# Source-list construction: one PSUM bank per list tile, with the node's tile part and in-tile part stored separately and added later

A Trainium2 kernel in raw Bass, reviewed for correctness before it was run.

## The reference

~~~python
import numpy as np
import jax
import jax.numpy as jnp
def _softmax(x, axis=-1):
    return jax.nn.softmax(x, axis=axis)
def _gelu(x):
    return jax.nn.gelu(x, approximate=True)
def _silu(x):
    return jax.nn.silu(x)
def _sigmoid(x):
    return jax.nn.sigmoid(x)
def _layernorm(x, axis=-1, eps=1e-05):
    m = jnp.mean(x, axis=axis, keepdims=True)
    v = jnp.var(x, axis=axis, keepdims=True)
    return (x - m) / jnp.sqrt(v + eps)
def _scatter_add(tgt, idx, src, axis=0):
    return tgt.at[idx].add(src)
def _segment_sum(src, seg, n):
    return jax.ops.segment_sum(src, seg, n)
kernel_name = 'mk_adj_resnorm_d2_adj_r2_1547cb'
def setup_inputs(seed: int=0):
    np.random.seed(seed)
    _w = jnp.asarray
    def _rec_inputs():
        import jax
        import jax.numpy as jnp
        _gk = jax.random.key(seed)
        x = -0.0004776 + 1.001 * jax.random.normal(jax.random.fold_in(_gk, 1), (4096, 512), jnp.float32)
        _w = (1.0 + jnp.arange(4096, dtype=jnp.float32)) ** (-0.5)
        _w = _w / _w.mean()
        _pij = jnp.clip(0.00195312 * _w[:, None] * _w[None, :], 0.0, 1.0)
        _a = jax.random.uniform(jax.random.fold_in(_gk, 2), (4096, 4096)) < _pij
        _a = jnp.logical_or(_a, jnp.eye(4096, dtype=bool))
        _af = _a.astype(jnp.float32)
        adj = _af
        return (x, adj)
    x, adj = _rec_inputs()
    def _L0_gnn_setup():
        import jax, jax.numpy as jnp
        import numpy as np
        N, H, E, HEADS = (1500, 512, 10000, 8)
        DK = H // HEADS
        key = jax.random.key(seed)
        k1, k2, k3, k4 = jax.random.split(key, 4)
        inst_feature = jax.random.normal(k1, (N, H), dtype=jnp.float32)
        rel_pair_index = jax.random.randint(k2, (E, 2), 0, N, dtype=jnp.int64)
        agg = jnp.zeros((N, N), dtype=jnp.float32)
        agg = agg.at[rel_pair_index[:, 0], rel_pair_index[:, 1]].set(1.0)
        agg = agg.at[jnp.arange(N), jnp.arange(N)].set(1.0)
        std = float(np.sqrt(2.0 / (H + DK)))
        Wq = jax.random.normal(k3, (H, H), dtype=jnp.float32) * std
        Wk = jax.random.normal(k4, (H, H), dtype=jnp.float32) * std
        bq = jnp.zeros((H,), dtype=jnp.float32)
        bk = jnp.zeros((H,), dtype=jnp.float32)
        return {'inst_feature': inst_feature, 'aggregator_matrix': agg, 'rel_pair_index': rel_pair_index, 'Wq': Wq, 'bq': bq, 'Wk': Wk, 'bk': bk}
    _L0_gnn_all = _L0_gnn_setup()
    _L0_gnn_in = {k: v for k, v in _L0_gnn_all.items() if k in ('rel_pair_index', 'Wq', 'bq', 'Wk', 'bk')}
    del _L0_gnn_all
    def _L1_gnn_setup():
        import jax, jax.numpy as jnp
        import numpy as np
        ALPHA = 0.2
        NEG = -9000000000000000.0
        N, NFEAT, NHID, NHEADS = (2048, 512, 64, 8)
        EMB = NHID * NHEADS
        key = jax.random.key(seed)
        ks = jax.random.split(key, 16)
        x = jax.random.normal(ks[0], (N, NFEAT), dtype=jnp.float32)
        adj = (jax.random.uniform(ks[1], (N, N)) < 0.01).astype(jnp.float32)
        adj = jnp.maximum(adj, jnp.eye(N, dtype=jnp.float32))
        s = 0.05
        W = jax.random.normal(ks[2], (NHEADS, NFEAT, NHID), dtype=jnp.float32) * s
        a1 = jax.random.normal(ks[3], (NHEADS, NHID), dtype=jnp.float32) * s
        a2 = jax.random.normal(ks[4], (NHEADS, NHID), dtype=jnp.float32) * s
        W1 = jax.random.normal(ks[5], (EMB // 2, EMB), dtype=jnp.float32) * s
        b1 = jnp.zeros((EMB // 2,), dtype=jnp.float32)
        W2 = jax.random.normal(ks[6], (NFEAT // 4, EMB // 2), dtype=jnp.float32) * s
        b2 = jnp.zeros((NFEAT // 4,), dtype=jnp.float32)
        W3 = jax.random.normal(ks[7], (NFEAT // 2, NFEAT // 4), dtype=jnp.float32) * s
        b3 = jnp.zeros((NFEAT // 2,), dtype=jnp.float32)
        W4 = jax.random.normal(ks[8], (NFEAT, NFEAT // 2), dtype=jnp.float32) * s
        b4 = jnp.zeros((NFEAT,), dtype=jnp.float32)
        return {'x': x, 'adj': adj, 'W': W, 'a1': a1, 'a2': a2, 'W1': W1, 'b1': b1, 'W2': W2, 'b2': b2, 'W3': W3, 'b3': b3, 'W4': W4, 'b4': b4}
    _L1_gnn_all = _L1_gnn_setup()
    _L1_gnn_in = {k: v for k, v in _L1_gnn_all.items() if k in ('W', 'a1', 'a2', 'W1', 'b1', 'W2', 'b2', 'W3', 'b3', 'W4', 'b4')}
    del _L1_gnn_all
    return {'x': x, 'adj': adj, 'L0_gnn_rel_pair_index': _L0_gnn_in['rel_pair_index'], 'L0_gnn_Wq': _L0_gnn_in['Wq'], 'L0_gnn_bq': _L0_gnn_in['bq'], 'L0_gnn_Wk': _L0_gnn_in['Wk'], 'L0_gnn_bk': _L0_gnn_in['bk'], 'L1_gnn_W': _L1_gnn_in['W'], 'L1_gnn_a1': _L1_gnn_in['a1'], 'L1_gnn_a2': _L1_gnn_in['a2'], 'L1_gnn_W1': _L1_gnn_in['W1'], 'L1_gnn_b1': _L1_gnn_in['b1'], 'L1_gnn_W2': _L1_gnn_in['W2'], 'L1_gnn_b2': _L1_gnn_in['b2'], 'L1_gnn_W3': _L1_gnn_in['W3'], 'L1_gnn_b3': _L1_gnn_in['b3'], 'L1_gnn_W4': _L1_gnn_in['W4'], 'L1_gnn_b4': _L1_gnn_in['b4']}
def reference(x, adj, L0_gnn_rel_pair_index, L0_gnn_Wq, L0_gnn_bq, L0_gnn_Wk, L0_gnn_bk, L1_gnn_W, L1_gnn_a1, L1_gnn_a2, L1_gnn_W1, L1_gnn_b1, L1_gnn_W2, L1_gnn_b2, L1_gnn_W3, L1_gnn_b3, L1_gnn_W4, L1_gnn_b4):
    import jax
    import jax.numpy as jnp
    def _L0_gnn_ref(inst_feature, aggregator_matrix, rel_pair_index, Wq, bq, Wk, bk):
        import jax, jax.numpy as jnp
        import numpy as np
        N, H, E, HEADS = (1500, 512, 10000, 8)
        DK = H // HEADS
        n = inst_feature.shape[0]
        sub = rel_pair_index[:, 0]
        obj = rel_pair_index[:, 1]
        q = (inst_feature[sub] @ Wq.T + bq).reshape(-1, HEADS, DK)
        k = (inst_feature[obj] @ Wk.T + bk).reshape(-1, HEADS, DK)
        att = ((q * k).sum(-1) / np.sqrt(DK)).T.astype(inst_feature.dtype)
        scores = jnp.zeros((HEADS, n, n), dtype=inst_feature.dtype)
        scores = scores.at[:, sub, obj].set(att)
        mask = (1.0 - aggregator_matrix).astype(bool)
        scores = jnp.where(mask[None], -jnp.inf, scores)
        di = jnp.arange(n)
        scores = scores.at[:, di, di].set(1e-07)
        attn = jax.nn.softmax(scores, axis=2)
        aggregator_factor = attn.sum(axis=0) / HEADS
        return aggregator_factor @ inst_feature
    def _L1_gnn_ref(x, adj, W, a1, a2, W1, b1, W2, b2, W3, b3, W4, b4):
        import jax, jax.numpy as jnp
        import numpy as np
        ALPHA = 0.2
        NEG = -9000000000000000.0
        N, NFEAT, NHID, NHEADS = (2048, 512, 64, 8)
        EMB = NHID * NHEADS
        Wh = jnp.einsum('nf,hfd->hnd', x, W)
        e_src = jnp.einsum('hnd,hd->hn', Wh, a1)
        e_dst = jnp.einsum('hnd,hd->hn', Wh, a2)
        e = jax.nn.leaky_relu(e_src[:, :, None] + e_dst[:, None, :], ALPHA)
        e = jnp.where(adj[None] > 0, e, NEG)
        att = jax.nn.softmax(e, axis=-1)
        h = jnp.einsum('hnm,hmd->hnd', att, Wh)
        h = jax.nn.elu(h)
        enc = jnp.transpose(h, (1, 0, 2)).reshape(x.shape[0], -1)
        out = jax.nn.relu(enc @ W1.T + b1)
        out = jax.nn.relu(out @ W2.T + b2)
        out = jax.nn.relu(out @ W3.T + b3)
        out = out @ W4.T + b4
        return out
    x = _layernorm(x + _L0_gnn_ref(x, adj, L0_gnn_rel_pair_index, L0_gnn_Wq, L0_gnn_bq, L0_gnn_Wk, L0_gnn_bk), axis=-1)
    x = _layernorm(x + _L1_gnn_ref(x, adj, L1_gnn_W, L1_gnn_a1, L1_gnn_a2, L1_gnn_W1, L1_gnn_b1, L1_gnn_W2, L1_gnn_b2, L1_gnn_W3, L1_gnn_b3, L1_gnn_W4, L1_gnn_b4), axis=-1)
    return x
_drawn_inputs = setup_inputs
def setup_inputs(seed=0):
    import zlib
    import numpy as np
    out = dict(_drawn_inputs(seed))
    spreads = {'L0_gnn_bq': (0.0, 2.0),
     'L0_gnn_bk': (0.0, 2.0),
     'L1_gnn_b1': (0.0, 0.674),
     'L1_gnn_b2': (0.0, 0.353),
     'L1_gnn_b3': (0.0, 0.1),
     'L1_gnn_b4': (0.0, 0.1)}
    factors = {'L0_gnn_Wq': 102.411, 'L0_gnn_Wk': 98.79, 'L1_gnn_a1': 22.992, 'L1_gnn_a2': 4.095}
    for name, (base, spread) in spreads.items():
        noise = np.random.default_rng([zlib.crc32(name.encode()), seed]).standard_normal(out[name].shape)
        drawn = base * np.exp(spread * noise) if base else spread * noise
        out[name] = jnp.asarray(drawn.astype(out[name].dtype))
    for name, factor in factors.items():
        out[name] = (out[name] * factor).astype(out[name].dtype)
    return out
~~~

## The kernel before

This version passed the check below.

Parts that the change does not touch are left out, as marked.

~~~python
import concourse.bass as bass
from concourse import mybir
from contextlib import ExitStack
P = 128
N, F, H, DH = 4096, 512, 8, 64
NT, KF = N // P, F // P
RP, RC = 125, 80
RT = -(-RP * RC // P)
LIST = (RT + 1) * P
SEC, SECS = 512, N // 512
DS, NS = 256, N // 256
GT = 4
MG = 3
ROW = H * (DH + 1) + H
CH = 4
PIECES = NT // CH
SR = 32
CR = 16
DIAG, EPS = 1e-7, 1e-5
SHIFT = 34.0
BIG = 1.0e30
OFF = 16384.0
M1, M2, M3 = 256, 128, 256
f32, f16, i32, u8 = mybir.dt.float32, mybir.dt.float16, mybir.dt.int32, mybir.dt.uint8
ALU = mybir.AluOpType
ACT = mybir.ActivationFunctionType
AX = mybir.AxisListType.X
# ... lines 28 to 36 left out
def stage(nc, ctx, of):
# ... lines 38 to 42 left out
    def sb(name, shape, dt=f32):
        return ctx.enter_context(nc.sbuf_tensor(f"{of}_{name}", shape, dt))
    def ps(name, shape):
        return ctx.enter_context(nc.psum_tensor(f"{of}_{name}", shape, f32))
    def sem(name):
        sems.append(nc.alloc_semaphore(f"{of}_{name}"))
# ... lines 49 to 52 left out
def make_kept(nc, ctx):
    k = Kept()
    def sb(name, shape, dt=f32):
        return ctx.enter_context(nc.sbuf_tensor(name, shape, dt))
    def dram(name, shape, dt=f32):
        return nc.dram_tensor(name, shape, dt, kind="Internal").ap()
# ... lines 59 to 70 left out
    k.rows_st = ctx.enter_context(nc.semaphore("rows_st"))
# ... lines 72 to 83 left out
def split_features(nc, k, ins, xs):
    with ExitStack() as ctx:
# ... lines 86 to 95 left out
        w_in, const_in = sem("w_in"), sem("const_in")
        dve_step, own_ready, max_ready = sem("dve_step"), sem("own_ready"), sem("max_ready")
        scale_ready, high_ready, split_done = sem("scale_ready"), sem("high_ready"), sem("split_done")
        block = ctx.enter_context(nc.Block())
# ... lines 100 to 111 left out
        def _(dve):
            step = Chain(dve, dve_step)
            nc.vector.memset(k.ones[:, :], 1.0)
            dve.wait_ge(w_in, 48)
# ... lines 116 to 123 left out
            for i in range(PIECES):
                dve.wait_ge(x_in[i], 16)
                last = nc.vector.tensor_reduce(part_max[:, i:i + 1],
                                               x_sb[:, CH * i:CH * (i + 1), :].rearrange("p t f -> p (t f)"),
                                               AX, ALU.max, apply_absolute_value=True)
            step.then(last)
            nc.vector.tensor_reduce(own_max[:, :], part_max[:, :], AX, ALU.max).then_inc(own_ready, 1)
# ... lines 131 to 134 left out
            step.then(nc.vector.tensor_scalar(k.scale[:, 0:1].bitcast(i32), exponent[:, :],
                                              -1.0, float(268 << 23), ALU.mult, ALU.add))
            nc.vector.tensor_scalar(k.scale[:, 1:2].bitcast(i32), exponent[:, :],
                                    float(-(14 << 23)), None, ALU.add).then_inc(scale_ready, 1)
            dve.wait_ge(scale_ready, 1)
            for i in range(PIECES):
# ... lines 141 to 157 left out
def neighbour_sums(nc, k, ins, xs, key_row):
    with ExitStack() as ctx:
        sb, ps, sem = stage(nc, ctx, "sums")
        R = 4
# ... lines 162 to 188 left out
        consts, fills, pairs_ld = sem("consts"), sem("fills"), sem("pairs_ld")
        pool_step, gate, dve_step, keys_ready, sp_gate = sem("pool_step"), sem("gate"), sem("dve_step"), sem("keys_ready"), sem("sp_gate")
        flag_ld, tot_st, tot_ld, list_st, row_ld = (sem("flag_ld"), sem("tot_st"), sem("tot_ld"),
                                                    sem("list_st"), sem("row_ld"))
# ... lines 193 to 238 left out
        def _(pe):
            pe.sem_inc(sums_done, R)
            pe.wait_ge(consts, 1)
            with pe.Fori(0, SECS) as s:
                pe.wait_ge(agg_ready, s + 1)
                for c in range(PIECES):
                    pe.wait_ge(cast_done, s * PIECES + c + 1 + R)
                    for q in range(CH):
                        j = CH * c + q
                        for i in range(4):
# ... lines 249 to 252 left out
                            last = nc.tensor.matmul(ps_deg[:, i:i + 1], block_t, one16[:, :],
                                                    start=(j == 0 and i == 0), stop=(j == NT - 1),
                                                    skip_group_check=True)
                    last.then_inc(sums_done, 1)
        @block.vector
        def _(dve):
# ... lines 259 to 264 left out
            nc.vector.memset(rows0[:, :, H:SR], 0.0).then_inc(consts, 1)
            step = Chain(dve, dve_step)
            dve.wait_ge(pairs_ld, 16)
            nc.vector.tensor_copy(sub[:, :], pairs[:, :, 0])
            step.then(nc.vector.tensor_copy(obj[:, :], pairs[:, :, 1]))
            nc.vector.tensor_tensor(apart[:, :], sub[:, :], obj[:, :], ALU.not_equal)
            step.then(nc.vector.scalar_tensor_tensor(key[:, :], obj[:, :], float(N), sub[:, :], ALU.mult, ALU.add))
            nc.vector.tensor_copy(key_i[:, :], key[:, :]).then_inc(keys_ready, 1)
            with dve.Fori(0, SECS) as s:
# ... lines 274 to 374 left out
def relation_scores(nc, k, ins, key_row, att_all, weight_all):
    with ExitStack() as ctx:
# ... lines 377 to 380 left out
        key_col = sb("key_col", [P, 1])
        hit = sb("hit", [P, LIST], mybir.dt.bfloat16)
        times, share = sb("times", [P, 1]), sb("share", [P, 1])
        diag, same = sb("diag", [P, P]), sb("same", [P, P])
# ... lines 385 to 403 left out
        drop_ready, ex_ready, terms_ready, sums_ready, new_ready = (sem("drop_ready"), sem("ex_ready"),
                                                                    sem("terms_ready"), sem("sums_ready"),
                                                                    sem("new_ready"))
        dve_step, gate, blanks = sem("dve_step"), sem("gate"), sem("blanks")
        LINKS = 24
        block = ctx.enter_context(nc.Block())
# ... lines 410 to 423 left out
        def _(dve):
# ... lines 425 to 427 left out
            def tile(t):
                step = Chain(dve, dve_step, t * LINKS)
                dve.wait_ge(key_ld, 16 * (t + 1))
                decode_tile(nc, dve, step, key_col, got)
                nc.vector.tensor_scalar(diag[:, :], k.ident[:, :], got.seg[:, 0:1], None,
                                        ALU.mult).then_inc(diag_ready, 1)
                step.then(nc.vector.tensor_scalar(hit[:, :], key_row[:, :], key_col[:, 0:1], 0.0,
                                                  ALU.is_equal, ALU.add, accum_out=times[:, :]))
                step.then(nc.vector.tensor_scalar(times[:, :], times[:, :], 1.0, None, ALU.max))
                step.then(nc.vector.reciprocal(share[:, :], times[:, :]))
# ... lines 438 to 473 left out
        def _(pe):
            pe.wait_ge(w_ld, 64)
            n = pe.value_load(k.nlist[0:1, 0:1], min_val=0, max_val=RP * RC)
            def tile(t):
                pe.wait_ge(diag_ready, t + 1)
                nc.tensor.matmul(ps_seg[:, 0:P], k.ones[:, :], diag[:, :], start=True,
                                 stop=True).then_inc(seg_ready, 1)
                pe.wait_ge(gath_ld, 48 * (t + 1))
                for x_rows, turned_ps in ((x_sub, ps_xs), (x_obj, ps_xo)):
# ... lines 483 to 487 left out
                for xt, wt, out, b in ((xt_sub, wq, ps_q, 0), (xt_obj, wk, ps_k, 1)):
                    for f in range(KF):
                        nc.tensor.matmul(out[:, :], xt[:, P * f:P * (f + 1)], wt[:, f, :], start=(f == 0),
                                         stop=False)
                    last = nc.tensor.matmul(out[:, :], k.ones[0:1, :], bqk[0:1, b, :], start=False, stop=True)
                last.then_inc(qk_ready, 1)
                pe.wait_ge(attd_ready, t + 1)
                for b in range(2):
                    last = nc.tensor.matmul(ps_att[:, b, :], k.ones[:, :],
                                            att_diag[:, 4 * b:4 * (b + 1), :].rearrange("p h f -> p (h f)"),
                                            start=True, stop=True)
                last.then_inc(att_spread, 1)
                pe.wait_ge(terms_ready, t + 1)
                nc.tensor.matmul(ps_seg[:, P:P + H + 1], same[:, :], terms[:, :], start=True,
                                 stop=True).then_inc(sums_ready, 1)
            listed_tiles(pe, n, tile)
        @block.scalar
# ... lines 505 to 535 left out
def node_coefficients(nc, k, ins, c_all, cx_all):
    with ExitStack() as ctx:
# ... lines 538 to 547 left out
        st_ld, loop_ld, rows_st = sem("st_ld"), sem("loop_ld"), sem("rows_st")
        dve_step, ex_ready, bias_ready, rows_ready = sem("dve_step"), sem("ex_ready"), sem("bias_ready"), sem("rows_ready")
        block = ctx.enter_context(nc.Block())
        @block.sync
        def _(sp):
# ... lines 553 to 556 left out
            sp.dma_start(k.empty_d.rearrange("(t p) o -> p (t o)", p=P), empty[:, :],
                         allow_slow_non_contiguous=True).then_inc(rows_st, 16)
            sp.wait_ge(rows_st, 32)
        @block.scalar
# ... lines 561 to 567 left out
        def _(dve):
            step = Chain(dve, dve_step)
            nc.vector.memset(diag_bias[:, :], DIAG).then_inc(bias_ready, 1)
            nc.vector.tensor_scalar(empty[:, :], k.deg[:, :], 0.0, None, ALU.is_equal)
# ... lines 572 to 579 left out
            step.then(nc.vector.tensor_tensor(z[:, :, :], z[:, :, :], stats[:, :, H:2 * H], ALU.add))
            step.then(nc.vector.tensor_scalar(z[:, :, :], z[:, :, :], float(H), None, ALU.mult))
            step.then(nc.vector.reciprocal(rows[:, :, H:2 * H], z[:, :, :]))
            nc.vector.tensor_copy(rows[:, :, 0:H], stats[:, :, 0:H]).then_inc(rows_ready, 1)
# ... lines 584 to 590 left out
def relation_values(nc, k, ins, att_all, weight_all):
    with ExitStack() as ctx:
# ... lines 593 to 607 left out
        value_ready, val_summed, new_ready = sem("value_ready"), sem("val_summed"), sem("new_ready")
        dve_step, gate = sem("dve_step"), sem("gate")
        LINKS = 16
        block = ctx.enter_context(nc.Block())
# ... lines 612 to 620 left out
        def _(dve):
            n = dve.value_load(k.nlist[0:1, 0:1], min_val=0, max_val=RP * RC)
            def tile(t):
                step = Chain(dve, dve_step, t * LINKS)
                dve.wait_ge(key_ld, 16 * (t + 1))
                decode_tile(nc, dve, step, key_col, got)
# ... lines 627 to 648 left out
        def _(pe):
            n = pe.value_load(k.nlist[0:1, 0:1], min_val=0, max_val=RP * RC)
            def tile(t):
                pe.wait_ge(diag_ready, t + 1)
                nc.tensor.matmul(ps_seg[:, 0:P], k.ones[:, :], diag[:, :], start=True,
                                 stop=True).then_inc(seg_ready, 1)
                pe.wait_ge(value_ready, t + 1)
                nc.tensor.matmul(ps_val[:, :], same[:, :], value[:, :], start=True,
                                 stop=True).then_inc(val_summed, 1)
            listed_tiles(pe, n, tile)
        @block.scalar
# ... lines 660 to 677 left out
                gp.sem_inc(gate, 1)
                gp.indirect_dma_start(k.rel_d, bass.IndirectOffsetOnAxis(ap=first_i[:, 0:1], axis=0), rel_new[:, :],
                                      None, bounds_check=N - 1, oob_is_err=False).then_inc(new_st, 16)
                gp.wait_ge(new_st, 16 * (t + 1))
                gp.sem_inc(tile_done, 1)
            listed_tiles(gp, n, tile)
def source_index(nc, k, ins, ls):
    with ExitStack() as ctx:
        sb, ps, sem = stage(nc, ctx, "index")
        upto = sb("upto", [P, P], f16)
        cum = sb("cum", [NT, NS, P])
        cnt, cnt16 = sb("cnt", [NT, NS]), sb("cnt16", [NT, NS], f16)
        excl = sb("excl", [NT, NS])
        one16 = sb("one16", [NT, P], f16)
        slot_i, row_i, sec_i = sb("slot_i", [P, NT], i32), sb("row_i", [NT, N], i32), sb("sec_i", [P, NS], i32)
        total = sb("total", [P, NS])
        span = sb("span", [P, 2, NS])
        groups_i = sb("groups_i", [P, NS], i32)
        groups_f = sb("groups_f", [P, NS])
        ps_cum, ps_cnt = ps("ps_cum", [P, NS * P]), ps("ps_cnt", [P, 2, F])
        up_ready, cum_ps, cnt_ready, cnt_ps, sum_ready, diff_ps = (
            sem("up_ready"), sem("cum_ps"), sem("cnt_ready"), sem("cnt_ps"), sem("sum_ready"), sem("diff_ps"))
        iotas, dve_step, const_ld = sem("iotas"), sem("dve_step"), sem("const_ld")
        block = ctx.enter_context(nc.Block())
        @block.gpsimd
        def _(gp):
            nc.gpsimd.iota(slot_i[:, :], [[P, NT]], base=0, channel_multiplier=1)
            nc.gpsimd.iota(row_i[:, :], [[1, N]], base=0, channel_multiplier=0)
            nc.gpsimd.iota(sec_i[:, :], [[1, NS]], base=0, channel_multiplier=0).then_inc(iotas, 1)
        @block.sync
        def _(sp):
            sp.dma_start(ls.differ[:, :], ins["differ"]).then_inc(const_ld, 16)
            sp.dma_start(ls.tile_step[:, :], ins["tile_step"]).then_inc(const_ld, 16)
            sp.wait_ge(const_ld, 32)
        @block.tensor
        def _(pe):
            pe.wait_ge(up_ready, 1)
            for s in range(NS):
                last = nc.tensor.matmul(ps_cum[0:NT, P * s:P * (s + 1)], k.marks[:, s, :], upto[:, :],
                                        start=True, stop=True)
            last.then_inc(cum_ps, 1)
            pe.wait_ge(cnt_ready, 1)
            nc.tensor.matmul(ps_cnt[0:NT, 0, 0:NS], upto[0:NT, 0:NT], cnt16[:, :], start=True, stop=True)
            nc.tensor.matmul(ps_cnt[:, 1, 0:NS], one16[:, :], cnt16[:, :], start=True, stop=True).then_inc(cnt_ps, 1)
            pe.wait_ge(sum_ready, 1)
            pe.wait_ge(const_ld, 32)
            for a in range(4):
                last = nc.tensor.matmul(ps_cum[0:NT + 1, F * a:F * (a + 1)], ls.differ[:, 0:NT + 1],
                                        cum[:, 4 * a:4 * (a + 1), :].rearrange("t s p -> t (s p)"),
                                        start=True, stop=True)
            last.then_inc(diff_ps, 1)
        @block.vector
        def _(dve):
            step = Chain(dve, dve_step)
            nc.vector.memset(one16[:, :], 1.0)
            nc.vector.memset(ls.node[:, :, :], float(N))
            nc.vector.tensor_scalar(upto[:, :], k.before[:, :], -1.0, 1.0, ALU.mult, ALU.add).then_inc(up_ready, 1)
            dve.wait_ge(iotas, 1)
            nc.vector.tensor_copy(ls.slot[:, :], slot_i[:, :])
            nc.vector.tensor_copy(ls.slot_row[:, :], row_i[:, :])
            nc.vector.tensor_copy(ls.sec_no[:, :], sec_i[:, :])
            dve.wait_ge(cum_ps, 1)
            sums = ps_cum[0:NT, :].rearrange("t (s p) -> t s p", p=P)
            nc.vector.tensor_copy(cnt16[:, :], sums[:, :, P - 1]).then_inc(cnt_ready, 1)
            step.then(nc.vector.tensor_copy(cnt[:, :], sums[:, :, P - 1]))
            dve.wait_ge(cnt_ps, 1)
            step.then(nc.vector.tensor_tensor(excl[:, :], ps_cnt[0:NT, 0, 0:NS], cnt[:, :], ALU.subtract))
            nc.vector.tensor_scalar(ls.lead[:, :], excl[:, :], -1.0, 0.5, ALU.mult, ALU.add)
            nc.vector.tensor_tensor(cum[:, :, :], sums, excl[:, :].unsqueeze(2).broadcast_to([NT, NS, P]),
                                    ALU.add).then_inc(sum_ready, 1)
            step.then(nc.vector.tensor_scalar(groups_i[:, :], ps_cnt[:, 1, 0:NS], float(GT * P - 1), None, ALU.add))
            step.then(nc.vector.tensor_single_scalar(groups_i[:, :], groups_i[:, :], (GT * P).bit_length() - 1,
                                                     ALU.arith_shift_right))
            step.then(nc.vector.tensor_scalar(groups_f[:, :], groups_i[:, :], float(MG), None, ALU.max))
            nc.vector.tensor_copy(k.groups[:, :], groups_f[:, :])
            step.then(nc.vector.tensor_copy(span[:, 0, :], groups_f[:, :]))
            src, dist = 0, 1
            while dist < NS:
                nc.vector.tensor_copy(span[:, 1 - src, 0:dist], span[:, src, 0:dist])
                step.then(nc.vector.tensor_tensor(span[:, 1 - src, dist:NS], span[:, src, dist:NS],
                                                  span[:, src, 0:NS - dist], ALU.add))
                src, dist = 1 - src, 2 * dist
            nc.vector.tensor_tensor(k.first[:, :], span[:, src, :], groups_f[:, :], ALU.subtract)
            dve.wait_ge(diff_ps, 1)
            nc.vector.tensor_copy(ls.steps[:, :, 0:P], ps_cum[0:NT + 1, :].rearrange("t (s p) -> t s p", p=P))
            dve.wait_ge(const_ld, 32)
            nc.vector.tensor_copy(ls.steps[:, :, P], ls.tile_step[:, :].broadcast_to([NT + 1, NS]))
def section_groups(eng, k, s, group):
    n = eng.value_load(k.groups[0:1, bass.ds(s, 1)], min_val=MG, max_val=NT // GT)
    first = eng.value_load(k.first[0:1, bass.ds(s, 1)], min_val=0, max_val=(NS - 1) * NT // GT)
    for q in range(MG):
        group(q, first + q)
    with eng.If(n > MG):
        with eng.Fori(MG, NT // GT) as q:
            with eng.If(n > q):
                group(q, first + q)
def source_lists(nc, k, ls):
    with ExitStack() as ctx:
        sb, ps, sem = stage(nc, ctx, "list")
        W = GT * P // 2
        begun = sb("begun", [NT + 1, 2, W])
        hit = sb("hit", [P, 2, P])
        found = sb("found", [P, 2, GT // 2])
        ps_row = [ps(f"ps_row{b}", [P, GT // 2, P + 1]) for b in range(2)]
        begun_ready, chosen, counted = sem("begun_ready"), sem("chosen"), sem("counted")
        ones_ready, dve_step, gate = sem("ones_ready"), sem("dve_step"), sem("gate")
        block = ctx.enter_context(nc.Block())
        @block.sync
        def _(sp):
            sp.wait_ge(k.rows_st, 16 * PIECES)
        @block.scalar
        def _(act):
            with act.Fori(0, NS) as s:
                def begin(q, g):
                    for b in range(2):
                        act.wait_ge(chosen, 2 * g + b + 1)
                        act.sem_inc(gate, 1)
                        nc.scalar.activation(begun[0:NT, b, :], ls.slot_row[:, bass.ds(q * GT * P + b * W, W)],
                                             ACT.Sign, bias=ls.lead[:, bass.ds(s, 1)]).then_inc(begun_ready, 1)
                section_groups(act, k, s, begin)
        @block.tensor
        def _(pe):
            pe.sem_inc(chosen, 2)
            pe.wait_ge(ones_ready, 1)
            with pe.Fori(0, NS) as s:
                def choose(q, g):
                    for b in range(2):
                        pe.wait_ge(begun_ready, 2 * g + b + 1)
                        pe.wait_ge(counted, 2 * g + b + 1)
                        pe.sem_inc(gate, 1)
                        for i in range(GT // 2):
                            last = nc.tensor.matmul(ps_row[b][:, i, :], begun[:, b, P * i:P * (i + 1)],
                                                    ls.steps[:, bass.ds(s, 1), :].rearrange("t o p -> t (o p)"),
                                                    start=True, stop=True)
                        last.then_inc(chosen, 1)
                section_groups(pe, k, s, choose)
        @block.vector
        def _(dve):
            nc.vector.memset(begun[NT:NT + 1, :, :], 1.0).then_inc(ones_ready, 1)
            dve.sem_inc(counted, 2)
            with dve.Fori(0, NS) as s:
                def count(q, g):
                    for b in range(2):
                        dve.wait_ge(chosen, 2 * g + b + 3)
                        for i in range(GT // 2):
                            m = q * GT + b * (GT // 2) + i
                            last = nc.vector.tensor_scalar(hit[:, i, :], ps_row[b][:, i, 0:P],
                                                           ls.slot[:, bass.ds(m, 1)], 0.0, ALU.is_le, ALU.add,
                                                           accum_out=found[:, b, i:i + 1])
                        last.then_inc(dve_step, 1)
                        dve.wait_ge(dve_step, 2 * g + b + 1)
                        nc.vector.tensor_tensor(
                            ls.node[:, bass.ds(s, 1), bass.ds(q * GT + b * (GT // 2), GT // 2)]
                            .rearrange("p o t -> p (o t)"), found[:, b, :], ps_row[b][:, :, P],
                            ALU.add).then_inc(counted, 1)
                section_groups(dve, k, s, count)
def list_rows(nc, k, ls):
    with ExitStack() as ctx:
        sb, ps, sem = stage(nc, ctx, "rows")
        dve_step = sem("dve_step")
        block = ctx.enter_context(nc.Block())
        @block.vector
        def _(dve):
            step = Chain(dve, dve_step)
            nc.vector.tensor_copy(k.index[:, :, :, 0], ls.node[:, :, :])
            step.then(nc.vector.scalar_tensor_tensor(ls.node[:, :, :], ls.node[:, :, :], float(NS),
                                                     ls.sec_no[:, :].unsqueeze(2).broadcast_to([P, NS, NT]),
                                                     ALU.mult, ALU.add))
            nc.vector.tensor_scalar(k.index[:, :, :, 1], ls.node[:, :, :], float(N * NS - 1), None, ALU.min)
class Lists:
    pass
def make_lists(sb):
    ls = Lists()
    ls.differ = sb("differ", [NT, NT + 1])
    ls.tile_step = sb("tile_step", [NT + 1, 1])
    ls.steps = sb("steps", [NT + 1, NS, P + 1])
    ls.lead = sb("lead", [NT, NS])
    ls.slot = sb("slot", [P, NT])
    ls.slot_row = sb("slot_row", [NT, N])
    ls.sec_no = sb("sec_no", [P, NS])
    ls.node = sb("node", [P, NS, NT])
    return ls
def project_nodes(nc, k, ins, c_all, cx_all, row_all, sd_all, s_row, x_sum):
    with ExitStack() as ctx:
        sb, ps, sem = stage(nc, ctx, "node")
        parts = sb("parts", [P, 2, 3, F])
        mixed = sb("mixed", [P, 2, F])
        x1 = sb("x1", [P, 2, F])
        x1_t = sb("x1_t", [P, 2, F])
        seen = sb("seen", [P, 2, 6])
        moments = sb("moments", [P, 2, 2])
        rstd, minus_half = sb("rstd", [P, 2]), sb("minus_half", [P, 1])
        ps_turn = [ps(f"ps_turn{b}", [P, F]) for b in range(2)]
        ps_wh = [ps(f"ps_wh{b}", [P, F]) for b in range(2)]
        ps_sd = [ps(f"ps_sd{b}", [P, F]) for b in range(2)]
        ps_srow = [ps(f"ps_srow{b}", [P, F]) for b in range(2)]
        part_ld = [sem(f"part_ld{b}") for b in range(2)]
        x1_st = [sem(f"x1_st{b}") for b in range(2)]
        parts_used, x1_ready, x1_summed = sem("parts_used"), sem("x1_ready"), sem("x1_summed")
        turned, turned_sb, projected, copied = sem("turned"), sem("turned_sb"), sem("projected"), sem("copied")
        dve_step, gate, pool_step = sem("dve_step"), sem("gate"), sem("pool_step")
        moments_ready, rstd_ready = sem("moments_ready"), sem("rstd_ready")
        LINKS = 3
        block = ctx.enter_context(nc.Block())
        @block.sync
        def _(sp):
            sp.sem_inc(x1_st[0], 16)
            sp.sem_inc(x1_st[1], 16)
            def load(t, b):
                sp.wait_ge(parts_used, t + 1)
                sp.sem_inc(gate, 1)
                for i, table in enumerate((k.agg_d, ins["x"], k.rel_d)):
                    sp.dma_start(parts[:, b, i, :], table[bass.ds(t * P, P), :]).then_inc(part_ld[b], 16)
            def store(t, b):
                sp.wait_ge(x1_ready, t + 1)
                sp.sem_inc(gate, 1)
                sp.dma_start(k.x1_d[bass.ds(t * P, P), :], x1[:, b, :]).then_inc(x1_st[b], 16)
            load(0, 0)
            load(1, 1)
            with sp.Fori(0, NT // 2 - 1) as pair:
                for b in range(2):
                    load(2 * pair + b + 2, b)
                    store(2 * pair + b, b)
            for b in range(2):
                store(NT - 2 + b, b)
            for b in range(2):
                sp.wait_ge(x1_st[b], 16 * (NT // 2 + 1))
        @block.vector
        def _(dve):
            dve.sem_inc(parts_used, 2)
            with dve.Fori(0, NT // 2) as pair:
                for b in range(2):
                    t = 2 * pair + b
                    step = Chain(dve, dve_step, t * LINKS)
                    dve.wait_ge(part_ld[b], 48 * (pair + 1))
                    step.then(nc.vector.scalar_tensor_tensor(mixed[:, b, :], parts[:, b, 0, :],
                                                             c_all[:, bass.ds(t, 1)], parts[:, b, 2, :],
# ... lines 915 to 996 left out
def attention_factors(nc, k, row_all, sd_all, s_row, x_sum, wh_sum):
    with ExitStack() as ctx:
# ... lines 999 to 1011 left out
        off_ready, v_ready, shift_ready, t_st = sem("off_ready"), sem("v_ready"), sem("shift_ready"), sem("t_st")
        x_turned, x_copied, sum_ready, dve_step = (sem("x_turned"), sem("x_copied"), sem("sum_ready"),
                                                   sem("dve_step"))
        g_ready, rows_ready, no_row_st = sem("g_ready"), sem("rows_ready"), sem("no_row_st")
        block = ctx.enter_context(nc.Block())
        @block.vector
        def _(dve):
            step = Chain(dve, dve_step)
            nc.vector.memset(no_row[:, :], 0.0)
            nc.vector.memset(shift[:, :], SHIFT).then_inc(shift_ready, 1)
# ... lines 1022 to 1058 left out
        def _(pe):
            for f in range(KF):
                last = nc.tensor.matmul(ps_x[:, f:f + 1], x_sum[:, P * f:P * (f + 1)], k.ones[:, 0:1], start=True,
                                        stop=True)
            last.then_inc(x_turned, 1)
            pe.wait_ge(x_copied, 1)
# ... lines 1065 to 1068 left out
            pe.wait_ge(max_ready, 1)
            nc.tensor.matmul(ps_small[0:H, 0:1], d_max[0:1, :], k.ones[0:1, 0:1], start=True,
                             stop=True).then_inc(col_ready, 1)
        @block.scalar
        def _(act):
# ... lines 1074 to 1085 left out
def attend(nc, k, adj_rows, wh_sum, num_all, den_all):
    with ExitStack() as ctx:
        sb, ps, sem = stage(nc, ctx, "att")
        HALF = GT // 2
        index = sb("index", [P, 2, HALF, 2], i32)
        rows = sb("rows", [P, GT, ROW])
        edges = sb("edges", [P, GT, DS])
        t_bc = sb("t_bc", [P, 2, H, DS])
        empty = sb("empty", [1, DS])
        n_row = sb("n_row", [1, 32])
        weights = sb("weights", [P, GT, H, DS])
        ps_num = [ps(f"ps_num{p}", [P, F]) for p in range(H // 2)]
        ps_den = [ps(f"ps_den{p}", [P, F]) for p in range(H // 4)]
        rows_ld = [sem(f"rows_ld{b}") for b in range(GT)]
        edges_ld = [sem(f"edges_ld{b}") for b in range(GT)]
        made, used, summed, copied = sem("made"), sem("used"), sem("summed"), sem("copied")
        t_ld, empty_ld, n_ready, pool_step, gate = (sem("t_ld"), sem("empty_ld"), sem("n_ready"), sem("pool_step"),
# ... lines 1103 to 1130 left out
        def _(gp):
            def section(s, odd):
                def fetch(q, g):
                    for half in range(2):
                        b = HALF * half
                        gp.wait_ge(made, GT * g + b + HALF)
                        gp.sem_inc(gate, 1)
                        nc.gpsimd.tensor_copy(
                            index[:, half, :, :],
                            k.index[:, bass.ds(s, 1), bass.ds(q * GT + b, HALF), :]
                            .rearrange("p o t c -> p (o t) c")).then_inc(pool_step, 1)
                        gp.wait_ge(pool_step, 2 * g + half + 1)
# ... lines 1143 to 1147 left out
                        for i in range(HALF):
                            gp.wait_ge(used, GT * g + b + i + 1)
                            gp.sem_inc(gate, 1)
                            gp.indirect_dma_start(rows[:, b + i, :], None, k.row_d,
# ... lines 1152 to 1156 left out
        def _(dve):
            nc.vector.memset(n_row[:, :], float(N)).then_inc(n_ready, 1)
            dve.sem_inc(made, GT)
            def section(s, odd):
                dve.wait_ge(t_ld, 16 * (s + 1))
                def weigh(q, g):
                    for b in range(GT):
                        dve.wait_ge(edges_ld[b], 16 * (g + 1))
                        dve.wait_ge(rows_ld[b], 16 * (g + 1))
                        dve.wait_ge(used, GT * g + b + 1)
                        for h in range(H):
                            last = nc.vector.scalar_tensor_tensor(
# ... lines 1169 to 1174 left out
        def _(pe):
            pe.sem_inc(used, GT)
            pe.wait_ge(n_ready, 1)
            def section(s, odd):
                pe.wait_ge(copied, s + 1)
                def add(q, g):
                    for b in range(GT):
                        first = isinstance(q, int) and q == 0 and b == 0
                        pe.wait_ge(made, GT * g + b + 1 + GT)
                        for h in range(H):
                            at = DH * (h % 2)
# ... lines 1186 to 1197 left out
                for h in range(H):
                    at = DH * (h % 2)
                    nc.tensor.matmul(ps_num[h // 2][at:at + DH, 0:DS], wh_sum[0:1, DH * h:DH * (h + 1)], empty[:, :],
                                     start=False, stop=True)
                for h in range(H):
                    at = 32 * (h % 4)
                    last = nc.tensor.matmul(ps_den[h // 4][at:at + 32, 0:DS], n_row[0:1, :], empty[:, :], start=False,
                                            stop=True, tile_position=(0, at))
                last.then_inc(summed, 1)
            sections(pe, section)
# ... lines 1208 to 1217 left out
def finish_nodes(nc, k, ins, num_all, den_all, out):
    with ExitStack() as ctx:
# ... lines 1220 to 1239 left out
        y_ready, y_free, base_ready = sem("y_ready"), sem("y_free"), sem("base_ready")
        dve_step, pool_step, gate = sem("dve_step"), sem("pool_step"), sem("gate")
        moments_ready, rstd_ready, rstd_step = sem("moments_ready"), sem("rstd_ready"), sem("rstd_step")
        PARAMS = 9
# ... lines 1244 to 1258 left out
        def _(dve):
# ... lines 1260 to 1278 left out
            def normalise(c):
                dve.wait_ge(y_part, 2 * c + 4)
                for i in range(4):
                    last = nc.vector.bn_stats(seen[:, i, :], y[:, i, :])
                last.then_inc(dve_step, 1)
                dve.wait_ge(dve_step, c + 1)
                dve.sem_inc(gate, 1)
                for i in range(4):
# ... lines 1287 to 1323 left out
        def _(pe):
            pe.wait_ge(par_ld, 16 * PARAMS)
            pe.sem_inc(den_spread, 2)
            def spread_sums(c, half):
                pe.wait_ge(den_ready, c + 1)
                pe.wait_ge(ratio_ready, 2 * c + half + 1)
                for p in range(2):
                    last = nc.tensor.matmul(ps_spread[p][:, :], pick[:, P * p:P * (p + 1)], den[:, half, :],
                                            start=True, stop=True)
                last.then_inc(den_spread, 1)
            def hidden1(c):
# ... lines 1335 to 1347 left out
            def hidden3(c):
                pe.wait_ge(hid_ready, 3 * c + 2)
                for m in range(2):
                    last = nc.tensor.matmul(ps_hid23[m][:, :], w3[:, P * m:P * (m + 1)], hid2[:, :], start=True,
                                            stop=True)
                last.then_inc(mlp_ready, 1)
            def output(c, half):
# ... lines 1355 to 1453 left out
def build(nc, ins, out):
    with ExitStack() as ctx:
        k = make_kept(nc, ctx)
        c_all = ctx.enter_context(nc.sbuf_tensor("c_all", [P, NT], f32))
        cx_all = ctx.enter_context(nc.sbuf_tensor("cx_all", [P, NT], f32))
        with nc.sbuf_tensor("key_row", [P, LIST], f32) as key_row:
            with nc.sbuf_tensor("xs", [P, NT, 2 * F], f16) as xs:
                split_features(nc, k, ins, xs)
                neighbour_sums(nc, k, ins, xs, key_row)
            with (nc.sbuf_tensor("att_all", [P, RT * H], f32) as att_all,
                  nc.sbuf_tensor("weight_all", [P, RT], f32) as weight_all):
# ... lines 1465 to 1467 left out
        wh_sum = ctx.enter_context(nc.sbuf_tensor("wh_sum", [1, F], f32))
        with nc.sbuf_tensor("row_all", [P, NT, ROW], f32) as row_all:
            with (nc.sbuf_tensor("sd_all", [P, NT, 2 * H], f32) as sd_all,
                  nc.sbuf_tensor("s_row", [H, N], f32) as s_row,
                  nc.sbuf_tensor("x_sum", [P, F], f32) as x_sum):
                project_nodes(nc, k, ins, c_all, cx_all, row_all, sd_all, s_row, x_sum)
                attention_factors(nc, k, row_all, sd_all, s_row, x_sum, wh_sum)
            with ExitStack() as lists:
                def sb(name, shape, dt=f32):
                    return lists.enter_context(nc.sbuf_tensor(f"lists_{name}", shape, dt))
# ... lines 1478 to 1481 left out
        num_all = ctx.enter_context(nc.sbuf_tensor("num_all", [P, 4, N], f32))
        den_all = ctx.enter_context(nc.sbuf_tensor("den_all", [P, 2, N], f32))
# ... lines 1484 to 1486 left out
_LAY = {
# ... lines 1488 to 1514 left out
def kernel(**inputs):
# ... lines 1516 to 1521 left out
    for name, lay in _LAY.items():
        a = _np.ascontiguousarray(lay(_np, given))
        arrays[f"in_{name}_dram"] = a
        ins[name] = nc.dram_tensor(f"in_{name}_dram", a.shape, mybir.dt.from_np(a.dtype), kind="ExternalInput").ap()
    out = nc.dram_tensor("out_0_dram", (N, F), f32, kind="ExternalOutput").ap()
# ... lines 1527 to 1529 left out
~~~

## The change

The list builder used to handle each group of four tiles as two halves, with two tiles sharing one PSUM tensor and a dependent add on VectorE after each half. The new version gives each of the GT tiles its own slice of `begun` and its own PSUM tensor, so ScalarE, TensorE and VectorE can run up to four tiles apart. The tile offset in column P goes straight into a new table, `ls.tile_node`, and the in-tile counts go into `ls.node` once per group. `list_rows` adds the two tables in a single instruction, and the fill values P and N - P keep unvisited slots at N.

~~~diff
--- before.py
+++ after.py
@@ -729,9 +729,10 @@
         @block.vector
         def _(dve):
             step = Chain(dve, dve_step)
             nc.vector.memset(one16[:, :], 1.0)
-            nc.vector.memset(ls.node[:, :, :], float(N))
+            nc.vector.memset(ls.node[:, :, :], float(P))
+            nc.vector.memset(ls.tile_node[:, :, :], float(N - P))
             nc.vector.tensor_scalar(upto[:, :], k.before[:, :], -1.0, 1.0, ALU.mult, ALU.add).then_inc(up_ready, 1)
             dve.wait_ge(iotas, 1)
             nc.vector.tensor_copy(ls.slot[:, :], slot_i[:, :])
             nc.vector.tensor_copy(ls.slot_row[:, :], row_i[:, :])
@@ -773,13 +774,12 @@
                 group(q, first + q)
 def source_lists(nc, k, ls):
     with ExitStack() as ctx:
         sb, ps, sem = stage(nc, ctx, "list")
-        W = GT * P // 2
-        begun = sb("begun", [NT + 1, 2, W])
-        hit = sb("hit", [P, 2, P])
-        found = sb("found", [P, 2, GT // 2])
-        ps_row = [ps(f"ps_row{b}", [P, GT // 2, P + 1]) for b in range(2)]
+        begun = sb("begun", [NT + 1, GT, P])
+        hit = sb("hit", [P, GT, P])
+        found = sb("found", [P, GT])
+        ps_row = [ps(f"ps_row{b}", [P, P + 1]) for b in range(GT)]
         begun_ready, chosen, counted = sem("begun_ready"), sem("chosen"), sem("counted")
         ones_ready, dve_step, gate = sem("ones_ready"), sem("dve_step"), sem("gate")
         block = ctx.enter_context(nc.Block())
         @block.sync
@@ -788,49 +788,44 @@
         @block.scalar
         def _(act):
             with act.Fori(0, NS) as s:
                 def begin(q, g):
-                    for b in range(2):
-                        act.wait_ge(chosen, 2 * g + b + 1)
+                    for b in range(GT):
+                        act.wait_ge(chosen, GT * g + b + 1)
                         act.sem_inc(gate, 1)
-                        nc.scalar.activation(begun[0:NT, b, :], ls.slot_row[:, bass.ds(q * GT * P + b * W, W)],
+                        nc.scalar.activation(begun[0:NT, b, :], ls.slot_row[:, bass.ds(q * GT * P + b * P, P)],
                                              ACT.Sign, bias=ls.lead[:, bass.ds(s, 1)]).then_inc(begun_ready, 1)
                 section_groups(act, k, s, begin)
         @block.tensor
         def _(pe):
-            pe.sem_inc(chosen, 2)
+            pe.sem_inc(chosen, GT)
             pe.wait_ge(ones_ready, 1)
             with pe.Fori(0, NS) as s:
                 def choose(q, g):
-                    for b in range(2):
-                        pe.wait_ge(begun_ready, 2 * g + b + 1)
-                        pe.wait_ge(counted, 2 * g + b + 1)
+                    for b in range(GT):
+                        pe.wait_ge(begun_ready, GT * g + b + 1)
+                        pe.wait_ge(counted, GT * g + b + 1)
                         pe.sem_inc(gate, 1)
-                        for i in range(GT // 2):
-                            last = nc.tensor.matmul(ps_row[b][:, i, :], begun[:, b, P * i:P * (i + 1)],
-                                                    ls.steps[:, bass.ds(s, 1), :].rearrange("t o p -> t (o p)"),
-                                                    start=True, stop=True)
-                        last.then_inc(chosen, 1)
+                        nc.tensor.matmul(ps_row[b][:, :], begun[:, b, :],
+                                         ls.steps[:, bass.ds(s, 1), :].rearrange("t o p -> t (o p)"),
+                                         start=True, stop=True).then_inc(chosen, 1)
                 section_groups(pe, k, s, choose)
         @block.vector
         def _(dve):
             nc.vector.memset(begun[NT:NT + 1, :, :], 1.0).then_inc(ones_ready, 1)
-            dve.sem_inc(counted, 2)
+            dve.sem_inc(counted, GT)
             with dve.Fori(0, NS) as s:
                 def count(q, g):
-                    for b in range(2):
-                        dve.wait_ge(chosen, 2 * g + b + 3)
-                        for i in range(GT // 2):
-                            m = q * GT + b * (GT // 2) + i
-                            last = nc.vector.tensor_scalar(hit[:, i, :], ps_row[b][:, i, 0:P],
-                                                           ls.slot[:, bass.ds(m, 1)], 0.0, ALU.is_le, ALU.add,
-                                                           accum_out=found[:, b, i:i + 1])
-                        last.then_inc(dve_step, 1)
-                        dve.wait_ge(dve_step, 2 * g + b + 1)
-                        nc.vector.tensor_tensor(
-                            ls.node[:, bass.ds(s, 1), bass.ds(q * GT + b * (GT // 2), GT // 2)]
-                            .rearrange("p o t -> p (o t)"), found[:, b, :], ps_row[b][:, :, P],
-                            ALU.add).then_inc(counted, 1)
+                    for b in range(GT):
+                        m = q * GT + b
+                        dve.wait_ge(chosen, GT * g + b + 1 + GT)
+                        nc.vector.tensor_scalar(hit[:, b, :], ps_row[b][:, 0:P], ls.slot[:, bass.ds(m, 1)], 0.0,
+                                                ALU.is_le, ALU.add, accum_out=found[:, b:b + 1]).then_inc(dve_step, 1)
+                        nc.vector.tensor_copy(ls.tile_node[:, bass.ds(s, 1), bass.ds(m, 1)]
+                                              .rearrange("p o t -> p (o t)"), ps_row[b][:, P:P + 1]).then_inc(counted, 1)
+                    dve.wait_ge(dve_step, GT * (g + 1))
+                    nc.vector.tensor_copy(ls.node[:, bass.ds(s, 1), bass.ds(q * GT, GT)]
+                                          .rearrange("p o t -> p (o t)"), found[:, :])
                 section_groups(dve, k, s, count)
 def list_rows(nc, k, ls):
     with ExitStack() as ctx:
         sb, ps, sem = stage(nc, ctx, "rows")
@@ -838,8 +833,9 @@
         block = ctx.enter_context(nc.Block())
         @block.vector
         def _(dve):
             step = Chain(dve, dve_step)
+            step.then(nc.vector.tensor_tensor(ls.node[:, :, :], ls.node[:, :, :], ls.tile_node[:, :, :], ALU.add))
             nc.vector.tensor_copy(k.index[:, :, :, 0], ls.node[:, :, :])
             step.then(nc.vector.scalar_tensor_tensor(ls.node[:, :, :], ls.node[:, :, :], float(NS),
                                                      ls.sec_no[:, :].unsqueeze(2).broadcast_to([P, NS, NT]),
                                                      ALU.mult, ALU.add))
@@ -855,8 +851,9 @@
     ls.slot = sb("slot", [P, NT])
     ls.slot_row = sb("slot_row", [NT, N])
     ls.sec_no = sb("sec_no", [P, NS])
     ls.node = sb("node", [P, NS, NT])
+    ls.tile_node = sb("tile_node", [P, NS, NT])
     return ls
 def project_nodes(nc, k, ins, c_all, cx_all, row_all, sd_all, s_row, x_sum):
     with ExitStack() as ctx:
         sb, ps, sem = stage(nc, ctx, "node")
~~~

## The check

The check is the build for the chip, then a run in the instruction-level simulator with its race detector on. The run must end, and the outputs must be finite and agree with the reference within bounds. The ways it can end:

A. it passes
B. a data race: two accesses to the same memory (SBUF, PSUM or DRAM) that nothing orders, a PSUM bank conflict among them
C. a semaphore race: a wait that different increments can meet, or an increment or clear that is not ordered with a wait and can change what the wait sees
D. deadlock or hang: instructions wait on each other for ever, whether the build finds the cycle, the simulator stops, or the run times out
E. NaN or inf turns up in an output or on the way
F. wrong values: finite, but they differ from the reference by more than the check allows
G. a read of memory that was never written or still holds another tile's data, or an access out of bounds
H. the build refuses the kernel: no space, an operand or instruction that the hardware rules do not allow, or a check of the builder such as low-precision accumulation
I. the chip stops the program with an error

## The review, before the run

Let t = GT*g + b. `section_groups` is unchanged. It runs exactly n groups per section, and `first` is the running sum of those n, so g is contiguous over all sections.

**`begun` (ScalarE writes, TensorE reads).** `pe.sem_inc(chosen, GT)` makes `chosen` equal 4 plus the matmuls done. ScalarE's `act.wait_ge(chosen, GT * g + b + 1)` therefore needs t-3 matmuls, so matmul t-4, the last reader of slot b, has finished. TensorE waits for `begun_ready` at t+1, with one increment per activation. Row NT is set once and covered by `ones_ready`.

**`ps_row[b]` (TensorE writes, VectorE reads).** VectorE waits for `chosen` at t+1+4, which means matmul t is done. `counted` starts at 4 and rises with the `tile_node` copy, the second and last reader of the bank. TensorE's wait at t+1 needs t-3 copies, so tile t-4 has been read. The `tensor_scalar` before that copy is earlier on the same in-order engine. The old code already let the last of two instructions signal for both.

**PSUM placement.** This place deserves the least trust. Each tensor is now 129 fp32, or 516 bytes, so three would fit in one 2 KiB bank. TensorE writes one while VectorE reads another, so sharing a bank would be a conflict. The old pair was 1032 bytes each. Packed end to end, the second would have run from 1032 to 2064, crossed the bank and shared bank 0 with the first. The old kernel passed, which fits an allocator that starts each tensor on a new bank. Only one that packs until a tensor would cross could break this. Four banks of eight are needed.

**`found` and `hit`.** `dve_step` gets one increment per `tensor_scalar`, so `dve.wait_ge(dve_step, GT * (g + 1))` covers all four accumulator writes before `found[:, :]` is read. It also orders the next group's rewrite of `hit` and `found` after this group's writes. The copy out of `found` signals nothing, and the next group overwrites `found[:, 0:1]`. No semaphore orders that pair: the next `chosen` wait reaches back only to the copy of tile 4g. It is a write after a read on one in-order engine. The passing kernel has the same shape in `list_rows`, where a copy reads `ls.node` and the next instruction overwrites it with no wait between.

**`ls.node` and `ls.tile_node`.** Each group writes its own columns. The fills come from `source_index`, an earlier Block. The sum is read in `list_rows`, a later Block. The old code already relied on Block ends for unsignalled writes, such as the last copy into `ls.steps`. In `list_rows`, the new add is inside `step.then`, so the copy into `k.index` sees the sum.

**Deadlock.** ScalarE depends on matmul t-4, TensorE on ScalarE t and VectorE t-4, and VectorE on matmul t. The opening credits of four break the cycle. The group-end wait is on VectorE's own earlier work.

**Values.** Visited slots give found + column P, as before. Unvisited slots give 128 + 3968 = 4096 = N. All are small integers, exact in fp32. Every element of `tile_node` is filled before use.

**Shapes and bounds.** The largest q is 7. `slot_row` ends at 7*512 + 3*128 + 128 = 4096, and m reaches at most 31. The node slice ends at 32. The `tile_node` slice is [P, 1] after the rearrange, matching `ps_row[b][:, P:P + 1]`. Two register offsets in one operand were already in use for `ls.node`.

**Space.** `tile_node` adds 2 KiB and `hit` 1 KiB per partition; `begun` stays at 2 KiB. This stage holds `row_all` (66 KiB) and modest lists, well below the attention stage with `num_all`, `den_all` and `weights`.

**Semaphore range.** `chosen` reaches at most 516, and `gate` is never waited on.

Chances: A 88%, B 5%, C 1%, D 1%, E 0.5%, F 1.5%, G 1%, H 1.5%, I 0.5%.

Forecast: A

## The result

The version failed with a data race.

~~~text
RaceCondition: Single-core race (core 0)
WRITE(list_found) without proper synchronization with prior op READ(list_found) which is DVE instruction #419, but this WRITE is only synchronized with DVE instructions through #417.
Prior Instruction I-3135 : DVE TensorCopy out=[dt.float32@lists_node_set:R[DVE_tmp_3136][[512, 128], [1, 4]]] in=[dt.float32@list_found_set:[[4, 128], [1, 4]]] 
Current Instruction I-3141 : DVE TensorScalarPtr wait:S[list_chosen]>=R[DVE_tmp_3138] out=[dt.float32@list_hit_set:[[512, 128], [1, 128]], dt.float32@list_found_set:[[4, 128], [1, 1]]] in=[dt.float32@list_ps_row0_set:[[129, 128], [1, 128]], dt.float32@lists_slot_set+4:[[32, 128], [1, 1]], 0] op0=AluOpType.is_le reverse0=False op1=AluOpType.add reverse1=False apply_transpose=False is_tensor_scalar_addr=False is_scalar_tensor_tensor=False is_tensor_tensor_scan=False negate_second_output=False  update:S[list_dve_step]++1
~~~

## The repair

A later version passed the same check. Against the failing version:

~~~diff
--- before.py
+++ after.py
@@ -775,18 +775,19 @@
 def source_lists(nc, k, ls):
     with ExitStack() as ctx:
         sb, ps, sem = stage(nc, ctx, "list")
         begun = sb("begun", [NT + 1, GT, P])
         hit = sb("hit", [P, GT, P])
         found = sb("found", [P, GT])
         ps_row = [ps(f"ps_row{b}", [P, P + 1]) for b in range(GT)]
         begun_ready, chosen, counted = sem("begun_ready"), sem("chosen"), sem("counted")
         ones_ready, dve_step, gate = sem("ones_ready"), sem("dve_step"), sem("gate")
+        found_kept = sem("found_kept")
         block = ctx.enter_context(nc.Block())
         @block.sync
         def _(sp):
             sp.wait_ge(k.rows_st, 16 * PIECES)
         @block.scalar
         def _(act):
             with act.Fori(0, NS) as s:
                 def begin(q, g):
                     for b in range(GT):
@@ -807,30 +808,32 @@
                         pe.sem_inc(gate, 1)
                         nc.tensor.matmul(ps_row[b][:, :], begun[:, b, :],
                                          ls.steps[:, bass.ds(s, 1), :].rearrange("t o p -> t (o p)"),
                                          start=True, stop=True).then_inc(chosen, 1)
                 section_groups(pe, k, s, choose)
         @block.vector
         def _(dve):
             nc.vector.memset(begun[NT:NT + 1, :, :], 1.0).then_inc(ones_ready, 1)
             dve.sem_inc(counted, GT)
+            dve.sem_inc(found_kept, 1)
             with dve.Fori(0, NS) as s:
                 def count(q, g):
+                    dve.wait_ge(found_kept, g + 1)
                     for b in range(GT):
                         m = q * GT + b
                         dve.wait_ge(chosen, GT * g + b + 1 + GT)
                         nc.vector.tensor_scalar(hit[:, b, :], ps_row[b][:, 0:P], ls.slot[:, bass.ds(m, 1)], 0.0,
                                                 ALU.is_le, ALU.add, accum_out=found[:, b:b + 1]).then_inc(dve_step, 1)
                         nc.vector.tensor_copy(ls.tile_node[:, bass.ds(s, 1), bass.ds(m, 1)]
                                               .rearrange("p o t -> p (o t)"), ps_row[b][:, P:P + 1]).then_inc(counted, 1)
                     dve.wait_ge(dve_step, GT * (g + 1))
                     nc.vector.tensor_copy(ls.node[:, bass.ds(s, 1), bass.ds(q * GT, GT)]
-                                          .rearrange("p o t -> p (o t)"), found[:, :])
+                                          .rearrange("p o t -> p (o t)"), found[:, :]).then_inc(found_kept, 1)
                 section_groups(dve, k, s, count)
 def list_rows(nc, k, ls):
     with ExitStack() as ctx:
         sb, ps, sem = stage(nc, ctx, "rows")
         dve_step = sem("dve_step")
         block = ctx.enter_context(nc.Block())
         @block.vector
         def _(dve):
             step = Chain(dve, dve_step)
~~~

## Which parts matter

Each of these was run through the same check:

- only the part of the repair at lines 784 to 784 (from `block = ctx.enter_context(nc.Block())`) of the failing version: failed with a data race, as before
- the repair without its part at lines 816 to 818 (from `with dve.Fori(0, NS) as s:`) of the failing version: failed with a data race, as before
- the repair without its part at lines 827 to 827 (from `.rearrange("p o t -> p (o t)"), found[:, :])`) of the failing version: deadlocked ("DeadlockException: Deadlock detected! / simulate(): machine quiescent with 5 timeline(s) still parked — deadlock: /   core 0 I-2834: parked on SemWait { wait: SyncWait { sync_type: semaphore, id: 102, ant_name: Some("list_chosen"), wait_mode: sem_ge_reg, wait_value: None, wait_reg: Some("Activation_tmp_2831") }, receive_overhead_ns: 4 }")

## Why

**Fault.** At the end of each group VectorE runs `nc.vector.tensor_copy(ls.node[:, bass.ds(s, 1), bass.ds(q * GT, GT)]`, reading `found[:, :]`. That copy increments nothing. The next group's first `tensor_scalar`, with `accum_out=found[:, b:b + 1]` at b = 0, overwrites column 0 of the same single buffer.

**What the waits cover.** Call the reading group g.
- The next group's first wait asks for `chosen` at 4(g+1)+0+1+4 = 4g+9. `chosen` starts at 4, so matmul 4g+4 is done.
- That matmul waited for `counted` at 4g+5. `counted` starts at 4, so 4g+1 `tile_node` copies are done, up to tile 4g's.
- `dve.wait_ge(dve_step, GT * (g + 1))` reaches further, to the group's fourth `tensor_scalar`. It stands before the `ls.node` copy, so it cannot cover that copy.

**The message.** The end of a group on VectorE is: `tensor_scalar` b = 3, `tile_node` copy b = 3, `ls.node` copy. If the numbering counts only such instructions, these are #417, #418 and #419. That matches "only synchronized with DVE instructions through #417". The writer reads `lists_slot_set+4` and `list_ps_row0_set`. So b = 0 and m = 4, which is q = 1, and the reader fits q = 0 just before it. The section is not identified. The same gap exists at every group boundary.

**Why the old version was clean.** Its `found` had two halves, and the `tensor_tensor` that read `found[:, b, :]` carried the `counted` increment. The next write of that half waited for `chosen` at 2g+b+3, behind a matmul set that needed `counted` at 2g+b+1. With two opening credits, that includes the previous group's reader of the half. The change moved `counted` to the `tile_node` copy and cut the reader of `found` out of this chain.

**Repair.** `.then_inc(found_kept, 1)` on the copy marks the read as finished. `dve.wait_ge(found_kept, g + 1)` stands before group g's first write. With one opening credit, it requires all g earlier copies to have completed. This is a real ordering between reader and writer, not a silenced check.

The runs of parts agree:
- Line 784 alone only allocates the semaphore, and the race stays.
- Without the part at 816 to 818, which holds both the wait and the opening credit, the race stays although the copy still increments.
- Without the increment at 827 the kernel deadlocks. In VectorE's code order the group 0 copy comes first and the group 1 wait for `found_kept` at 2 comes after it. The copy has passed without an increment and the value stays at 1, so no instruction can release the wait.

In that last run `counted` stops at 8 and TensorE parks at tile 8, which needs 9. `chosen` stops at 12 and ScalarE parks at tile 12, which needs 13. The printed park on `list_chosen` fits this. The other four parks are not printed.

No run removes the opening credit alone. By count, group 0 would then wait for 1, and the first increment would come from the copy behind that wait on the same engine (not run).

The repair leaves the fill values, `tile_node`, the four PSUM tensors, the credits of GT and the add in `list_rows` alone, and the later version passes.

**Not settled.** `list_rows` also has a copy that reads `ls.node`, directly followed by an in-place overwrite of `ls.node`, and that is accepted in the kernel before the change and in the repaired version. One visible difference is that the overwrite there reads and writes the same elements in the same pattern, while here an accumulator output lands on a wider read. Which rule of the detector separates the two is not shown, and `Chain` is left out.

## On a chip

Harm on a chip is not shown, and the order makes it unlikely: VectorE's queue is strict FIFO, the copy reads four elements per partition, and the next instruction must take in 128 elements before its accumulator lands. The Trainium skill, "VectorE: DVE Perf Modes", says the drain between instructions is no data-visibility fence, but it measures stale data only for a read after a write. This rests on that page, on the skill's page "PSUM — Partial Sum Buffer" for the queue order, and on the code; nothing shown tests a write after a read on hardware.

## The review in hindsight

The review found the exact pair and its reach: "No semaphore orders that pair: the next `chosen` wait reaches back only to the copy of tile 4g." It then dropped the suspicion with "It is a write after a read on one in-order engine. The passing kernel has the same shape in `list_rows`". B got 5%.

Two things were assumed. One was that engine order alone satisfies the race detector. The other was that one accepted pair vouches for another. The pairs differ: in `list_rows` the overwrite has the same element pattern as the read and also reads the buffer itself, while here a one-column accumulator output lands on a four-column read.

The diff gave stronger evidence. In the old kernel the instruction reading `found` carried `.then_inc(counted, 1)`, and working its counts through shows that each rewrite of a half waited for that half's previous reader. The new code moved the increment to an instruction that does not touch `found`, and made the buffer single. The question was what replaced the lost edge, and the review's own arithmetic had already answered that nothing did.

The rest held up: the counts for `begun`, `ps_row`, `chosen` and `counted`, the PSUM placement, the values and the space. The place named as least trusted, PSUM placement, was not where it failed.

## What to carry to other kernels

When a change moves a completion increment from one instruction to another, list every buffer the old instruction read and find what now orders the next write to each. A single buffer reused on each trip needs its reader, as well as its writers, ahead of the next write: here `dve_step` covered the writes to `found` and left the read open. Once a pair is found on VectorE that no semaphore orders, being on that one in-order engine does not close it for the race detector, and one accepted pair elsewhere does not vouch for another with a different access pattern.
